# A change to a kernel

A Trainium2 kernel in raw Bass. Each change is traced through the code before it is run; then its result is given, and at the end why.

## The inputs

From the reference program:

~~~python
kernel_name = 'mk_lm_tower_d4_tok_ids1024_r4_bbac9d'
~~~

The reference program's inputs, by name, type and shape:

~~~text
x: int32 [8, 256]
L0_tok_weight: float32 [50257, 256]
L0_attn_ln1_g: float32 [256]
L0_attn_ln1_b: float32 [256]
L0_attn_ln2_g: float32 [256]
L0_attn_ln2_b: float32 [256]
L0_attn_Wr: float32 [256, 256]
L0_attn_Ww: float32 [256, 256]
L0_attn_Wk: float32 [256, 256]
L0_attn_Wv: float32 [256, 256]
L0_attn_Wo: float32 [256, 256]
L0_attn_time_decay: float32 [256]
L0_attn_time_first: float32 [256]
L0_attn_Wkey: float32 [1024, 256]
L0_attn_Wval: float32 [256, 1024]
L0_attn_Wrec: float32 [256, 256]
L0_ffn_gate_w: float32 [8, 256]
L0_ffn_w1: float32 [8, 256, 256]
L0_ffn_w2: float32 [8, 256, 256]
L0_ffn_w3: float32 [8, 256, 256]
L0_ffn_sw1: float32 [256, 256]
L0_ffn_sw2: float32 [256, 256]
L0_ffn_sw3: float32 [256, 256]
L0_ffn_expert_bias: float32 [8]
L1_attn_c_attn_w: float32 [768, 256]
L1_attn_c_attn_b: float32 [768]
L1_attn_q2l_w: float32 [32, 16]
L1_attn_q2l_b: float32 [32]
L1_attn_kv2l_w: float32 [32, 16]
L1_attn_kv2l_b: float32 [32]
L1_attn_l2o_w: float32 [16, 32]
L1_attn_l2o_b: float32 [16]
L1_attn_wqk_w: float32 [32, 32]
L1_attn_wqk_b: float32 [32]
L1_attn_cproj_w: float32 [256, 256]
L1_attn_cproj_b: float32 [256]
L1_ffn_router_w: float32 [256, 8]
L1_ffn_w_in: float32 [8, 256, 256]
L1_ffn_b_in: float32 [8, 256]
L1_ffn_w_out: float32 [8, 256, 256]
L1_ffn_b_out: float32 [8, 256]
L2_attn_Wq: float32 [256, 256]
L2_attn_bq: float32 [256]
L2_attn_Wk: float32 [256, 256]
L2_attn_bk: float32 [256]
L2_attn_Wv: float32 [256, 256]
L2_attn_bv: float32 [256]
L2_attn_Wo: float32 [256, 256]
L2_attn_bo: float32 [256]
L2_attn_idx_k: int32 [40]
L2_ffn_w_g: float32 [8, 256]
L2_ffn_c_fc: float32 [8, 256, 1024]
L2_ffn_c_proj: float32 [8, 1024, 256]
L3_attn_Wq: float32 [256, 256]
L3_attn_bq: float32 [256]
L3_attn_Wk: float32 [256, 256]
L3_attn_bk: float32 [256]
L3_attn_Wv: float32 [256, 256]
L3_attn_bv: float32 [256]
L3_attn_Wo: float32 [256, 256]
L3_attn_bo: float32 [256]
L3_attn_decay_params: float32 [16, 2]
L3_attn_mix_weights: float32 [16, 2]
L3_ffn_w_gate: float32 [1024, 256]
L3_ffn_w_up: float32 [1024, 256]
L3_ffn_w_down: float32 [256, 1024]
~~~

## The kernel

This version passes the check below. Parts that the changes do not touch are left out, as marked.

~~~python
from contextlib import ExitStack
import numpy as np
import concourse.bass as bass
from concourse import mybir
F32 = mybir.dt.float32
BF16 = mybir.dt.bfloat16
I32 = mybir.dt.int32
U32 = mybir.dt.uint32
ALU = mybir.AluOpType
# ... lines 10 to 15 stand in the diff
B = 8
S = 256
ST = S // P
T = B * S
NT = T // P
LN_EPS = 1e-5
ROUND = 1.5 * 2.0 ** 23
class Shared:
    pass
class Signals:
    def __init__(self, nc):
        self.nc, self.held = nc, []
    def __call__(self, name):
        self.held.append(self.nc.alloc_semaphore(name))
        return self.held[-1]
    def __enter__(self):
        return self
    def __exit__(self, *failed):
        if not failed[0]:
            self.nc.clear_and_free_semaphores(self.held)
            self.nc.all_engine_barrier()
        return False
def bc(ap, shape):
    return ap.unsqueeze(1).broadcast_to(shape)
def row_ap(vec, parts=P):
    return vec.partition_broadcast(parts)
def col_ap(vec):
    return vec.rearrange("(c p) -> p c", p=P)
def kxn(w):
    return w.rearrange("(c p) n -> p c n", p=P)
def normed(v, src, out, stats, mv, rstd, var_sem, rstd_sem, count):
    for t in range(ST):
        v.bn_stats(stats[:, t, :], src(t))
    v.drain()
    for t in range(ST):
        v.bn_aggr(mv[:, t, :], stats[:, t, :])
    v.drain()
    v.tensor_scalar(mv[:, :, 1:2], mv[:, :, 1:2], LN_EPS, None, ALU.add).then_inc(var_sem, 1)
    v.wait_ge(rstd_sem, count)
    for t in range(ST):
        v.tensor_scalar(out[:, t, :], src(t), mv[:, t, 0:1], rstd[:, t, 0:1], ALU.subtract, ALU.mult)
    v.drain()
def rstd_of(g, sh, mv, rstd, var_sem, rstd_sem, count):
    g.wait_ge(var_sem, count)
    g.tensor_tensor(rstd[:], mv[:, :, 1:2], sh.minus_half[:], ALU.pow).then_inc(rstd_sem, 1)
def turn(pe, out, src, ident):
    for c in range(DC):
        for t in range(ST):
            last = pe.transpose(out[:, c, t * P:(t + 1) * P], src[:, t, c * P:(c + 1) * P], ident)
    return last
def project(pe, out, w, xT, m0, m=P):
    chunks = xT.shape[1]
    for c in range(chunks):
        last = pe.matmul(out, w[:, c, m0:m0 + m], xT[:, c, :], start=(c == 0), stop=(c == chunks - 1))
    return last
def project_rows(pe, out, xT, w, t):
    chunks = xT.shape[1]
    for c in range(chunks):
        last = pe.matmul(out, xT[:, c, t * P:(t + 1) * P], w[:, c, :], start=(c == 0), stop=(c == chunks - 1))
    return last
def setup_constants(nc, ctx, sh):
    sb = lambda name, shape, dt=F32: ctx.enter_context(nc.sbuf_tensor(name, shape, dt))
    sh.h = sb("h", [P, NT, D])
    sh.ident = sb("ident", [P, P])
    sh.identb = sb("identb", [P, P], BF16)
    sh.ones = sb("ones", [P, P])
    sh.above = sb("above", [P, P])
    sh.minus_half = sb("minus_half", [P, ST, 1])
    filled = nc.alloc_semaphore("filled")
    with nc.Block() as block:
        @block.gpsimd
        def _(g):
            g.memset(sh.ident[:], 0.0)
            g.memset(sh.identb[:], 0.0)
            g.memset(sh.ones[:], 1.0)
            g.memset(sh.above[:], 1.0)
            g.memset(sh.minus_half[:], -0.5)
            g.drain().then_inc(filled, 1)
            g.wait_ge(filled, 1)
            for m in (sh.ident, sh.identb):
# ... lines 96 to 811 left out
H = 16
# ... lines 813 to 920 left out
def attention_weights(nc, ctx, name, kind):
# ... lines 922 to 934 left out
    if kind == "sparse":
# ... lines 936 to 942 left out
def load_attention(sp, wt, kind, w, cleared, came):
# ... lines 944 to 983 left out
    if kind == "sparse":
# ... lines 985 to 987 left out
def attention(nc, sh, name, kind, wt, results, shared=False, masks=None, ternary=None):
    latent, sparse, decayed = kind == "latent", kind == "sparse", kind == "decay"
# ... lines 990 to 994 left out
    LATE = 0 if sparse else 1
    PICK_HEADS = (5, 7, 8, 9, 10)
    ACT_COPIES = [not sparse or h >= 7 for h in range(H)]
    with ExitStack() as ctx, Signals(nc) as signals:
# ... lines 999 to 1053 left out
        if sparse:
# ... lines 1055 to 1085 left out
        with nc.Block() as block:
# ... lines 1087 to 1098 left out
            def _(g):
# ... lines 1100 to 1116 left out
                if sparse:
# ... lines 1118 to 1153 left out
            def _(pe):
# ... lines 1155 to 1161 left out
                def first_scores(b, p):
                    pe.wait_ge(z["qq_ready" if latent else "q_ready"], b + 1)
                    if sparse:
# ... lines 1165 to 1167 left out
                    scores(b, p, 0)
                def turn_probs(b, h):
                    pe.wait_ge(z["exp_ready"], b * H + h + 1)
                    for t in range(ST):
                        for kb in range(KEYS[t] // P):
                            at = t * P if kb == 0 else S + (t * P if not latent else 0)
                            last = pe.transpose(Bk[:, h % 2, at:at + P], pr[h % 2][:, SCOL[t] + kb * P:SCOL[t] + (kb + 1) * P],
                                                sh.ident[:])
                    last.then_inc(z["pT_ps"], 1)
                def values(b, p, h):
                    pe.wait_ge(copies[h], b * ACT_COPIES.count(ACT_COPIES[h]) + copied_before[h] + 1)
                    c, r, odd = head_rows(h)
                    out = c_ps[r:r + GROUP_ROWS, c, :]
                    for kb in range(ST):
                        v_ = vl[p][:, kb, h, :] if latent else (ve, vo)[odd][p][:, kb, h // 2, :, :].rearrange("p a d -> p (a d)")
                        q0 = S - P if latent and kb else 0
                        last = pe.matmul(out[:, q0:S], v_, prT[h % 2][:, kb * S:kb * S + S - q0],
                                         start=(kb == 0 and (latent or not odd)),
                                         stop=(kb == ST - 1 and (latent or odd == 1)))
                    if h == H - 1:
                        last.then_inc(z["o_ps"], 1)
                def prepare(b, p, step):
                    if step == 4:
                        pe.wait_ge(z["xn_ready"], b + 1)
                        turn(pe, D0, xn, sh.ident[:]).then_inc(z["turned"], 1)
                        if sparse:
                            for c in range(DC):
                                for t in range(ST):
                                    last = pe.matmul(D1[:, c, 0:SAMPLES], xn[:, t, c * P:(c + 1) * P], pick[:, t, :],
                                                     start=(t == 0), stop=(t == ST - 1))
                            last.then_inc(z["xs_ps"], 1)
                    if step == 5:
                        pe.wait_ge(z["xT_ready"], b + 1)
                        for c in range(DC):
                            last = project(pe, (D1 if latent else C1)[:, c, :], Wq, xT, c * P)
                        last.then_inc(z["q_ps"], 1)
                    if step == (5 if latent else 6):
                        for c in range(DC):
                            last = project(pe, D0[:, c, :], Wk, xT, c * P)
                        last.then_inc(z["k_ps"], 1)
                    if latent:
                        whole = chunks4(Dk)
                        if step == 6:
                            pe.wait_ge(z["q_ready"], b + 1)
                            for c in range(DC):
                                last = project(pe, D1[:, c, :], Wv, xT, c * P)
                            last.then_inc(z["v_ps"], 1)
                        for at, src, stat, ready, done in (
                                (7, qf, bd_q, ("k_ready", "vf_ready"), "ql_ps"), (8, kf, bd_k, ("ql_ready",), "kl_ps"),
                                (10, ql, rot, ("vl_ready",), "rq_ps"), (11, kl, rot, ("qsin_ready",), "rk_ps"),
                                (12, qr, bd_qk, ("qr_ready", "ksin_ready"), "qk_ps")):
                            if step == at:
                                for n in ready:
                                    pe.wait_ge(z[n], b + 1)
                                for j in range(4):
                                    blocks = stat in (bd_q, bd_k)
                                    last = pe.matmul(whole[:, j, :], stat[:, j % 2, :] if blocks else stat[:],
                                                     src[:, j // 2 if blocks else j, :], start=True, stop=True)
                                last.then_inc(z[done], 1)
                        if step == 9:
                            pe.wait_ge(z["kl_ready"], b + 1)
                            for t in range(ST):
                                for c in range(DC):
                                    last = pe.matmul(Dk[:, t, c * D:(c + 1) * D], vf[:, c, t * P:(t + 1) * P], bd_kv[:],
                                                     start=True, stop=True)
                            last.then_inc(z["vl_ps"], 1)
                        return
                    if step == 7:
                        if sparse:
                            pe.wait_ge(z["xs_ready"], b + 1)
                        for t in range(ST):
                            last = project_rows(pe, D1[:, t, :], xT, Wv, t)
                        last.then_inc(z["v_ps"], 1)
                    if sparse and step == 8:
                        pe.wait_ge(z["q_ready"], b + 1)
                        pe.wait_ge(z["qo_ready"], b + 1)
                        for c in range(DC):
                            project(pe, C1[:, c, 0:SAMPLES], Wk, xsT, c * P)
                        for c in range(DC):
                            for k in range(DC):
# ... lines 1248 to 1255 stand in the diff
                            pe.wait_ge(z["ss_read"], b * ST + 1)
                        else:
                            pe.wait_ge(z["k_ready"], b + 1)
                        for c in range(DC):
                            out = (Dk[:, 0, :], C[:, 1, :])[c] if t == 0 else (Dk[:, 1, :], Dk[:, 0, :])[c]
# ... lines 1261 to 1267 stand in the diff
                        last.then_inc(z["m_ps"], 1)
                def tail(b, p, step):
                    if step == LATE:
                        pe.wait_ge(z["rwide_ready"], b + 1)
                        for t in range(ST):
                            for c in range(CC):
                                last = pe.transpose(chunks4(Dk)[:, c, t * P:(t + 1) * P],
                                                    rwide[:, t, :, :].rearrange("p h v -> p (h v)")[:, c * P:(c + 1) * P],
                                                    sh.ident[:])
                        last.then_inc(z["r_ps"], 1)
                    if sparse and step == LATE:
                        pe.wait_ge(z["rows_ready"], b + 1)
                        for c in range(DC):
                            last = pe.matmul(D1[:, c, :], headsel[:, c * P:(c + 1) * P], mrow[p][:], start=True, stop=True)
                        last.then_inc(z["kept_ps"], 1)
                    if latent and step == LATE + 2:
                        pe.wait_ge(z["ctx_ready"], b + 1)
                        for c in range(DC):
                            for j in range(2):
                                last = pe.matmul(D0[:, c, :], bd_o[:, j, :], cT[:, 2 * c + j, :], start=(j == 0),
                                                 stop=(j == 1))
                        last.then_inc(z["y_ps"], 1)
                    if step == LATE + 3:
                        pe.wait_ge(z["y_ready" if latent else "ctx_ready"], b + 1)
                        for t in range(ST):
                            last = project_rows(pe, (D1 if latent else C1)[:, t, :], yT if latent else cT, Wo, t)
                        last.then_inc(z["out_ps"], 1)
                def sequence(b, p, before, after):
                    for h in range(H):
                        turn_probs(b, h)
                        if h + 2 < H:
                            scores(b, p, h + 2)
                        elif after and h + 2 == H:
                            first_scores(b + 1, 1 - p)
                        elif after:
                            scores(b + 1, 1 - p, 1)
                        if h >= 1:
                            if h == 1 and before:
                                pe.wait_ge(z["ctx_read"], b)
                            values(b, p, h - 1)
                        elif before:
                            values(b - 1, 1 - p, H - 1)
                        if before:
                            tail(b - 1, 1 - p, h)
                        if after:
                            if h == 5 and before:
                                pe.wait_ge(z["out_read"], b)
                            prepare(b + 1, 1 - p, h)
                        if ternary and not before and h == 12:
                            ternary.add_partitions(pe, sh.ones[:], C1[:, 0, 0:3])
                def first():
                    if sparse:
                        pe.wait_ge(z["pick_ready"], 1)
                    for step in range(H):
                        prepare(0, 0, step)
                    first_scores(0, 0)
                    scores(0, 0, 1)
                def last():
                    values(B - 1, 1, H - 1)
                    for step in range(H):
                        tail(B - 1, 1, step)
                walk(pe, first, sequence, last)
            @block.scalar
            def _(a):
                def exps(b, p, h):
                    a.wait_ge(z["neg_ready"], b * H + h + 1)
                    for t in range(ST):
                        cols = slice(SCOL[t], SCOL[t] + KEYS[t])
                        src = sm[h % 2][:, cols] if latent or decayed else A[:, h % 2, cols]
                        a.activation(pr[h % 2][:, cols], src, ACT.Exp, bias=negmax[:, h, t:t + 1],
                                     accum_out=rsum[p][:, t, h:h + 1])
                    a.drain().then_inc(z["exp_ready"], 1)
                def copy_turned(b, h):
                    a.wait_ge(z["pT_ps"], b * H + h + 1)
                    a.copy(prT[h % 2][:], Bk[:, h % 2, 0:SW]).then_inc(z["pT_ready_a"], 1)
                def prepare(b, p, step):
                    if step == 4:
                        a.wait_ge(z["turned"], b + 1)
                        if sparse:
                            for c in range(DC):
# ... lines 1348 to 1369 left out
                    if step == 5:
                        a.wait_ge(z["q_ps"], b + 1)
                        for i, q in enumerate((qe[p],) if sparse else (qe[p], qo[p])):
# ... lines 1373 to 1375 left out
                        if sparse:
# ... lines 1377 to 1385 left out
                    if sparse and step == 8:
# ... lines 1387 to 1422 left out
            def _(v):
# ... lines 1424 to 1435 left out
                            v.tensor_reduce(negmax[:, h, t:t + 1], src[:, SCOL[t]:SCOL[t] + KEYS[t]], AXX, ALU.max, negate=True)
                        v.drain().then_inc(z["neg_ready"], 1)
                    else:
                        v.tensor_reduce(negmax[:, h, :], src.rearrange("p (t k) -> p t k", t=ST), AXX, ALU.max,
                                        negate=True).then_inc(z["neg_ready"], 1)
                def copy_turned(b, h):
                    v.wait_ge(z["pT_ps"], b * H + h + 1)
                    v.tensor_copy(prT[h % 2][:], Bk[:, h % 2, 0:SW]).then_inc(z["pT_ready_v"], 1)
                def sum_samples(b, t):
                    v.wait_ge(z["ss_ps"], b * ST + t + 1)
                    for c in range(DC):
                        bank = (Dk[:, 0, :], C[:, 1, :])[c] if t == 0 else (Dk[:, 1, :], Dk[:, 0, :])[c]
                        src = bank[:, 0:8 * SAMPLES].rearrange("p (h u) -> p h u", u=SAMPLES)
                        v.tensor_reduce(smax[:, t, 8 * c:8 * c + 8], src, AXX, ALU.max)
                        v.tensor_reduce(ssum[:, t, 8 * c:8 * c + 8], src, AXX, ALU.add)
                    v.drain().then_inc(z["ss_read"], 1)
                def combine(b, p, k):
                    rows = lambda t: sh.h[:, ds(b * ST + t, 1), :]
                    if k == 0 and shared:
                        v.wait_ge(z[f"shared{p}"], b * 8 + (16 - 8 * p))
                        v.tensor_tensor(sh.h[:, ds(b * ST, ST), :], sh.h[:, ds(b * ST, ST), :], from_shared[p][:], ALU.add)
                        v.drain()
                    if k == 0:
                        each = 16 * K * ST
                        v.wait_ge(z[f"gathered{p}"], b * (each // 2) + (each - each // 2 * p))
                    for t in range(ST):
                        v.scalar_tensor_tensor(rows(t), gathered[p][:, k * ST + t:k * ST + t + 1, :],
                                               sh.weight[:, ds(b * ST + k * NT + t, 1)], rows(t), ALU.mult, ALU.add)
                    if k == K - 1:
                        v.drain().then_inc(z["added"], 1)
                    else:
                        v.drain()
                def prepare(b, p, step):
                    if step < K:
                        combine(b, p, step)
                    if step == 2:
                        for t in range(ST):
                            v.bn_stats(stats[:, t, :], sh.h[:, ds(b * ST + t, 1), :])
                        v.drain()
                        for t in range(ST):
                            v.bn_aggr(mv[:, t, :], stats[:, t, :])
                        v.drain()
                        v.tensor_scalar(mv[:, :, 1:2], mv[:, :, 1:2], LN_EPS, None, ALU.add).then_inc(z["var"], 1)
                    if step == 3:
                        v.wait_ge(z["rst"], b + 1)
                        for t in range(ST):
                            v.tensor_scalar(xn[:, t, :], sh.h[:, ds(b * ST + t, 1), :], mv[:, t, 0:1], rstd[:, t, 0:1],
                                            ALU.subtract, ALU.mult)
                        v.drain().then_inc(z["xn_ready"], 1)
                    if step == 7:
                        v.tensor_tensor(sh.h[:, ds(b * ST, ST), :], sh.h[:, ds(b * ST, ST), :], bc(bo[:], [P, ST, D]), ALU.add)
                        v.drain()
                    if latent:
                        if step == 10:
                            v.wait_ge(z["vl_ps"], b + 1)
                            v.tensor_tensor(vl[p][:].rearrange("p t h l -> p (t h) l"),
                                            Dk[:].rearrange("p a (h l) -> p (a h) l", l=LAT),
                                            bc(bl_v[:], [P, ST * H, LAT]), ALU.add).then_inc(z["vl_ready"], 1)
                        if step == 11:
                            v.wait_ge(z["rq_ps"], b + 1)
                            v.tensor_tensor(t2[:], chunks4(Dk), bc(sin[:], [P, 4, S]), ALU.mult).then_inc(z["qsin_ready"], 1)
                        if step == 12:
                            v.wait_ge(z["rk_ps"], b + 1)
                            v.tensor_tensor(kr[p][:], chunks4(Dk), bc(sin[:], [P, 4, S]), ALU.mult).then_inc(z["ksin_ready"], 1)
                            v.drain()
                        if step == 13:
                            v.wait_ge(z["kcos_ready"], b + 1)
                            v.tensor_tensor(kr[p][:], kr[p][:], t1[:], ALU.add).then_inc(z["kr_ready"], 1)
                        return
                    if sparse and step == 6:
                        v.wait_ge(z["q_ready"], b + 1)
                        for c in range(DC):
                            last = v.tensor_scalar(qo[p][:, c, :], C1[:, c, :], parity[:, 1:2], bqp[:, 1, c:c + 1],
                                                   ALU.mult, ALU.add)
                        last.then_inc(z["qo_ready"], 1)
                    if step == 8:
                        v.wait_ge(z["v_ps"], b + 1)
                        for i, dst in enumerate((ve[p], vo[p])):
                            for t in range(ST):
                                v.tensor_tensor(dst[:, t, :, i, :], D1[:, t, :].rearrange("p (n a d) -> p n a d", a=2, d=HD)[:, :, i, :],
# ... lines 1516 to 1535 stand in the diff
                def pick_queries(p, h):
                    if h in PICK_HEADS:
                        v.max(best8[:], mwork[:])
                        v.drain()
                        v.match_replace(mwork[:], best8[:], mwork[:], NEG)
                        v.drain()
                    if h == PICK_HEADS[-1]:
                        v.tensor_scalar(mrow[p][:], mwork[:], NEG, None, ALU.is_equal)
                        v.drain().then_inc(z["rows_ready"], 1)
                def reciprocals(b, p):
                    v.wait_ge(z["exp_ready"], b * H + H)
                    v.reciprocal(rden[:], rsum[p][:]).then_inc(z["rden_ready"], 1)
                def tail(b, p, step):
                    if step == LATE + 1:
                        v.wait_ge(z["r_ps"], b + 1)
                        v.wait_ge(z["ctx_read"], b + 1)
                        v.tensor_tensor(cT[:], ctx_raw[:], chunks4(Dk)[:, 0:CC, :], ALU.mult)
                        if not sparse:
                            v.drain().then_inc(z["ctx_ready"], 1)
                    if sparse and step == LATE + 2:
                        v.wait_ge(z["kept_ps"], b + 1)
                        for c in range(DC):
                            v.tensor_scalar(mpart[:, c, :], D1[:, c, :], meanT[p][:, 1, c:c + 1], meanT[p][:, 0, c:c + 1],
                                            ALU.mult, ALU.add)
                        v.drain()
                        v.tensor_tensor(cT[:], cT[:], D1, ALU.mult)
                        v.drain()
                        v.tensor_tensor(cT[:], cT[:], mpart[:], ALU.add)
                        v.drain().then_inc(z["ctx_ready"], 1)
                    if step == LATE + 4:
                        v.wait_ge(z["out_ps"], b + 1)
                        v.tensor_tensor(sh.h[:, ds(b * ST, ST), :], sh.h[:, ds(b * ST, ST), :], D1 if latent else C1, ALU.add)
                        v.drain().then_inc(z["out_read"], 1)
                def sequence(b, p, before, after):
                    for h in range(H):
                        if h + 1 < H:
# ... lines 1572 to 1578 stand in the diff
                        if sparse:
                            pick_queries(p, h)
                        if before:
# ... lines 1582 to 1587 stand in the diff
                            if h == 13:
                                ternary.means(v, C1[:, 0, 0:3])
                        if ternary and not after and 4 <= h < 13:
                            ternary.quantise(v, h - 4)
                def first():
                    if latent:
                        v.wait_ge(z["consts"], 1)
                    else:
                        for i in range(2):
                            v.tensor_scalar(bqp[:, i, :], bq[:], parity[:, i:i + 1], None, ALU.mult)
                        for t in (*ve, *vo):
                            v.memset(t[:], 0.0)
                        if sparse:
                            v.tensor_scalar(bqs[:], bq[:], float(HD) ** -0.5, None, ALU.mult)
                        v.drain().then_inc(z["bqp_ready"], 1)
                    if sparse:
                        v.wait_ge(z["iotas"], 1)
                        v.tensor_copy(idx_f[:], idx_i[:])
                        v.drain()
                        v.tensor_scalar(neg_i[:], idx_f[:], 0.0, float(S), ALU.is_lt, ALU.mult)
                        v.drain()
                        v.tensor_tensor(idx_f[:], idx_f[:], neg_i[:], ALU.add)
                        v.drain()
                        v.tensor_scalar(idx_f[:], idx_f[:], 0.0, float(S - 1), ALU.max, ALU.min)
                        v.drain()
                        for t in range(ST):
                            v.tensor_scalar(pick[:, t, :], idx_f[:], tok[:, t:t + 1], None, ALU.is_equal)
                        v.drain().then_inc(z["pick_ready"], 1)
                    for step in range(H):
                        prepare(0, 0, step)
                    row_max(0, 0)
                def last():
                    for step in range(H):
                        tail(B - 1, 1, step)
                walk(v, first, sequence, last)
def capacity_experts(nc, sh, buf, obuf, c_fc, c_proj, masks, decay_params, mix_weights):
    F = c_fc.shape[2] // DC
    FC = F // P
    CB = CAP // P
    HALF = CAP // 2
    GB = 3
    GROUPS = 2 * FC
    with ExitStack() as ctx, Signals(nc) as signals:
        sb = lambda n, shape, dt=F32: ctx.enter_context(nc.sbuf_tensor("x2_" + n, shape, dt))
        ps = lambda n, shape, dt=F32: ctx.enter_context(nc.psum_tensor("x2_" + n, shape, dt))
        sem = lambda n: signals("x2_" + n)
        wf = [sb(f"wf{p}", [P, DC, F]) for p in range(2)]
        wp = [sb(f"wp{p}", [P, FC, D]) for p in range(2)]
        xin = [sb(f"xin{p}", [P, CB, D]) for p in range(2)]
        xT = [sb(f"xT{p}", [P, DC, CAP]) for p in range(2)]
        hT = sb("hT", [P, FC, CAP])
        r = [sb(f"r{i}", [P, HALF]) for i in range(GB)]
        y = [sb(f"y{p}", [P, CB, D]) for p in range(2)]
        p_t = [ps(f"p_t{c}", [P, 4, P]) for c in range(DC + 1)]
        p_g = [ps(f"p_g{i}", [P, 512]) for i in range(GB)]
        p_o = [ps(f"p_o{i}", [P, D]) for i in range(2)]
        x_in, wf_in, wp_in, stored = ([sem(f"{n}{p}") for p in range(2)] for n in ("x_in", "wf_in", "wp_in", "stored"))
        turned, xT_ready, g_ready, relu_ready, h_ready, o_ready, y_ready = (
            sem(n) for n in ("turned", "xT_ready", "g_ready", "relu_ready", "h_ready", "o_ready", "y_ready"))
        sent = sem("sent")
        decays = DecayMasks(nc, ctx, signals, masks, decay_params, mix_weights)
        rows = lambda m, e: m[ds(e * CAP, CAP), :].rearrange("(p t) d -> p t d", t=CB)
        with nc.Block() as block:
            @block.sync
            def _(sp):
                def load_x(e, p):
                    sp.dma_start(xin[p][:], rows(buf, e)).then_inc(x_in[p], 16)
                def load(e, p):
                    sp.dma_start(wf[p][:].rearrange("p c n -> p (c n)"), c_fc[ds(e, 1), :, :].rearrange("a p n -> (a p) n")
                                 ).then_inc(wf_in[p], 16)
                    sp.dma_start(wp[p][:].rearrange("p c n -> p (c n)"), c_proj[ds(e, 1), :, :].rearrange("a p n -> (a p) n")
                                 ).then_inc(wp_in[p], 16)
                decays.sync(sp)
                for p in range(2):
                    load(p, p)
                sp.wait_ge(sent, 16 * KT)
                for p in range(2):
                    load_x(p, p)
                with sp.Fori(1, E // 2) as k:
                    for p in range(2):
# ... lines 1668 to 1915 left out
def tower(nc, a, out):
    buf = nc.dram_tensor("slots", (SLOTS + K * T, D), F32).ap()
    obuf = nc.dram_tensor("slot_results", (SLOTS, D), F32).ap()
    with ExitStack() as ctx:
# ... lines 1920 to 1935 left out
        with ExitStack() as outer:
            w = {n: a["L2_attn_" + n] for n in ("Wq", "bq", "Wk", "bk", "Wv", "bv", "Wo", "bo", "idx_k")}
            w["parity"] = a["parity"]
            wt = attention_weights(nc, outer, "a2", "sparse")
            with ExitStack() as moe:
                sh.xn_all = xn_all(moe, 1)
                route(nc, sh, "r1", a["L1_ffn_router_w"], "softmax", (wt, "sparse", w))
                expert_tiles(nc, sh, "x1", buf, obuf, a["L1_ffn_experts"], ROUTED_TILES, False, a["L1_ffn_b_out"])
            attention(nc, sh, "a2", "sparse", wt, obuf)
# ... lines 1945 to 2006 left out
~~~

## The check

Each version is built for the chip and then run in the instruction-level simulator with its race detector on. The run must end, and the outputs must be finite and agree with the reference within bounds. A version can fail by a data race, a semaphore race, a deadlock, NaN or inf, wrong values, a read of memory that it has not written, or a refusal by the build. The simulator fills memory that was never written with NaN and refuses most reads of bytes that still belong to an earlier tile.

## Change 1, to the kernel above

~~~diff
--- before.py
+++ after.py
@@ -10,6 +10,7 @@
 ACT = mybir.ActivationFunctionType
 AXX = mybir.AxisListType.X
 ds = bass.ds
+STAGES = 8
 P = 128
 D = 256
 DC = D // P
@@ -1248,8 +1249,8 @@
                                 last = pe.matmul(C1[:, c, 64:65], Wv[:, k, c * P:(c + 1) * P], xsum[:, k:k + 1],
                                                  start=(k == 0), stop=(k == DC - 1))
                         last.then_inc(z["ks_ps"], 1)
-                    if sparse and step in (10, 11):
-                        t = step - 10
+                    if sparse and step in (11, 12):
+                        t = step - 11
                         pe.wait_ge(z["kd_ready"], b + 1)
                         pe.wait_ge(z["v_ready"], b + 1)
                         if t:
@@ -1261,7 +1262,7 @@
                             last = pe.matmul(out[:, 0:8 * SAMPLES], qs[:, c, t * P:(t + 1) * P],
                                              kd[:, c, :, :].rearrange("p h u -> p (h u)"), start=True, stop=True)
                         last.then_inc(z["ss_ps"], 1)
-                    if sparse and step == 13:
+                    if sparse and step == 14:
                         pe.wait_ge(z["stand_ready"], b + 1)
                         for t in range(ST):
                             last = pe.transpose(D1[0:H, 0, t * P:(t + 1) * P], smax[:, t, :], sh.ident[:])
@@ -1516,20 +1517,20 @@
                                                 bv[:].rearrange("p (n a d) -> p n a d", a=2, d=HD)[:, :, i, :], ALU.add)
                         v.drain().then_inc(z["v_ready"], 1)
                     if sparse:
-                        if step == 9:
+                        if step == 10:
                             v.wait_ge(z["ks_ready"], b + 1)
                             for c in range(DC):
                                 v.tensor_tensor(kd[:, c, :, :], bc(ksT[:, c, :], [P, 8, SAMPLES]),
                                                 own[:].unsqueeze(2).broadcast_to([P, 8, SAMPLES]), ALU.mult)
                             v.tensor_scalar(meanT[p][:, 1, :], meanT[p][:, 0, :], -1.0, None, ALU.mult)
                             v.drain().then_inc(z["kd_ready"], 1)
-                        if step == 11:
+                        if step == 12:
                             sum_samples(b, 0)
-                        if step == 12:
+                        if step == 13:
                             sum_samples(b, 1)
                             v.scalar_tensor_tensor(smax[:], ssum[:], -1.0 / SAMPLES, smax[:], ALU.mult, ALU.add)
                             v.drain().then_inc(z["stand_ready"], 1)
-                        if step == 14:
+                        if step == 15:
                             v.wait_ge(z["m_ps"], b + 1)
                             v.tensor_copy(mwork[:], D1[0:H, 0, :])
                             v.drain()
@@ -1572,7 +1573,7 @@
                             row_max(b, h + 1)
                         elif after:
                             row_max(b + 1, 0)
-                        if h == H - 1:
+                        if h == H - 1 and not sparse:
                             reciprocals(b, p)
                         if not ACT_COPIES[h]:
                             copy_turned(b, h)
@@ -1582,6 +1583,8 @@
                             tail(b - 1, 1 - p, h)
                         if after:
                             prepare(b + 1, 1 - p, h)
+                        if h == H - 1 and sparse:
+                            reciprocals(b, p)
                         if ternary and not before:
                             if h in (7, 9, 11):
                                 ternary.add_up(v, (h - 7) // 2)
~~~

### Trace

1. The hunks in order.
 - A module constant `STAGES = 8` is added, and no printed line uses it.
 - PE `prepare`: the sample scores move from steps 10, 11 to 11, 12, with `t = step - 11`. They touch `Dk[:, 0, :]`, `C[:, 1, :]`, `Dk[:, 1, :]`, `kd`, `qs`, `ss_ps`.
 - PE: the transpose of `smax` into `D1[0:H, 0, ...]`, with `m_ps`, moves from 13 to 14.
 - VectorE: the `kd` build moves 9 to 10, `sum_samples` moves 11, 12 to 12, 13, and the copy of `D1` into `mwork` moves 14 to 15.
 - VectorE `sequence`: for sparse, `reciprocals` at h = 15 moves from before `copy_turned` to after `prepare`.

2. `STAGES` against other names: `ST`, `S` and `NT` are distinct and nothing printed reads it. It is inert.

3. Are all moved steps still executed? `first` runs `for step in range(H)` with H = 16, so steps 0 to 15 run. In `sequence`, `prepare(b + 1, 1 - p, h)` also covers h = 15. VectorE step 15, the highest, is reached. `t` is 0 at step 11 and 1 at step 12, as before.

4. Counts. Per b, `kd_ready` rises 1, `ss_ps` 2, `ss_read` 2, `stand_ready` 1, `m_ps` 1. For b = 0, t = 1 waits `ss_read` >= 1. For b = 3 it waits >= 7, reached after the first sum of b = 3. For b = 7 it waits >= 15. No increment moved to another semaphore.

5. Does the prologue deadlock? PE reaches step 11 and waits `kd_ready` >= 1. VectorE at step 10 waits `ks_ready`, which rests on PE step 8 (`ks_ps`) and ScalarE's step 8, whose body is left out. PE has issued step 8. PE step 12 waits `ss_read` >= 1, given by VectorE step 12 after PE step 11's `ss_ps`. VectorE step 13 needs PE step 12. PE step 14 needs `stand_ready` from step 13, and VectorE step 15 needs `m_ps` from step 14. The chain only goes forward.

6. Does the steady sequence deadlock? VectorE at h = 12 first does `row_max(b, 13)`, whose scores PE issues at h = 11 ahead of `prepare(…, 11)`. PE step 12 then waits on VectorE h = 12, which also needs `ss_ps` from PE step 11, already issued. VectorE h = 13 needs scores 14, issued at PE h = 12 before its step 12. At h = 14 `row_max(b, 15)` needs scores 15 from PE h = 13. PE h = 14 calls `first_scores(b + 1, …)` and then step 14, which needs `stand_ready` from VectorE h = 13. VectorE h = 15 needs the new first scores and `m_ps`, both from PE h = 14. The sparse lines in `first_scores` are left out; the printed wait there is `q_ready`, from earlier steps.

7. Does the moved `reciprocals` close a cycle? It waits `exp_ready` >= b * 16 + 16. That exp needs `neg_ready` from `row_max(b, 15)`, done at VectorE h = 14. Before it, VectorE h = 15 now waits `m_ps` from PE h = 14. PE h = 14 needs exp 14, copies for head 13 and `stand_ready`, none of which needs `rden_ready` in the printed lines. No cycle appears.

8. PSUM aliasing. `chunks4(Dk)` covers four chunks of S columns, 1024 fp32, so two banks. The declarations are left out; the uses suggest `D0` and `D1` are the halves of `Dk`, and `C1` is the second half of `C`. The rest assumes that overlap, the worse case.

9. Step 11 writes the first `Dk` half and `C[:, 1, :]`. Are earlier readers finished? `D0` held k at step 6; the t = 0 branch waits `k_ready`. `C1` held the `ks` results of step 8; `kd_ready` follows VectorE's wait on `ks_ready`. `D1` held v, read at VectorE step 8 before `v_ready`, which PE awaits. At t = 1, `ss_read` follows the drained reads of t = 0. Closed.

10. Step 14 writes `D1`, which t = 1's scores used. `stand_ready` comes after `sum_samples(b, 1)`, drained. Closed.

11. The sharpest question: VectorE's `v.tensor_copy(mwork[:], D1[0:H, 0, :])` now happens at h = 15. Can PE overwrite `D1` early in the next trip? At h = 0 of the next sequence PE runs `tail(…, 0)`, since `LATE` is 0 for sparse. It transposes `rwide` into `chunks4(Dk)` and then writes `D1` with `headsel`. `rows_ready` gives nothing: it comes from `pick_queries` at h = 10, before the copy. The first wait is `rwide_ready`. `rwide` carries the reciprocal denominators, whose signal is `rden_ready` on `v.reciprocal`. In the old position the reciprocal at h = 15 followed the step 14 copy. In the new position it still follows `prepare(…, 15)`, where the copy is followed by `v.drain()`. Thus copy, reciprocal, `rden_ready`, `rwide_ready`, PE write. The producer of `rwide` is left out, but it needs this trip's `rden`. The order survives because the reciprocal moved too.

12. After the prologue no tail runs in the first sequence. The next `D1` write is at h = 4, behind `xn_ready` from VectorE step 3 of that sequence, later on VectorE's FIFO queue than the drained copy.

13. `mwork` lifetime: the last read for the old b is `mrow[p]` at h = 10, drained; the write comes at h = 15, and the next pick at h = 5 of the next trip follows on the same engine.

14. `kd`, `smax`, `qs`: the next `kd` write at step 10 follows VectorE's earlier wait on `ss_ps`; `smax` is rewritten after VectorE waited `m_ps`. `qs` is rewritten only after a later `q_ps`, which PE issues after its reads; the Trainium skill says TensorE matmuls complete in program order. `meanT[1 - p][:, 1, :]` for the next batch is written at step 10, while the tail reads `meanT` of the old batch at h = 2.

15. Final sequence: `after` is false, so only the reciprocal runs late, and `last` tails wait `rwide_ready`. Latent and decay kinds keep `reciprocals` in place through `not sparse`.

16. Forecast: no fault found. The riskiest access is the `D1` read at VectorE step 15 against PE's tail at the next h = 0. It is closed by `if h == H - 1 and sparse: reciprocals(b, p)` following `prepare`. What remains is the unprinted `rwide` producer and the sparse lines of `first_scores`.

Verdict before the run: it passes the check (chance of passing: 90 in 100).

### Result

The version passed the check.

## Why change 1 passed

A near version failed with a data race:

~~~text
PsumBankConflict: PSUM bank conflict (core 0): PE WRITE(a2_D) and the earlier DVE READ(a2_D) both use PSUM bank 5, partitions 0-31, and nothing orders them: the earlier instruction is DVE instruction #1356 and engine PE is only synchronized with DVE instructions through #1355.
Prior Instruction I-7125 : DVE TensorCopy wait:S[a2_m_ps]>=2 out=[dt.float32@a2_mwork_set:[[256, 16], [1, 256]]] in=[dt.float32@a2_D_set+512:[[1024, 16], [1, 256]]] 
[cut]
~~~

From that version to this one:

~~~diff
--- before.py
+++ after.py
@@ -1574,5 +1574,5 @@
                         elif after:
                             row_max(b + 1, 0)
-                        if h == H - 1:
+                        if h == H - 1 and not sparse:
                             reciprocals(b, p)
                         if not ACT_COPIES[h]:
@@ -1584,4 +1584,6 @@
                         if after:
                             prepare(b + 1, 1 - p, h)
+                        if h == H - 1 and sparse:
+                            reciprocals(b, p)
                         if ternary and not before:
                             if h in (7, 9, 11):
~~~

The place that could most easily have broken is the VectorE read `v.tensor_copy(mwork[:], D1[0:H, 0, :])`, which now runs at step 15, the last of the sequence. In the next sequence PE starts `tail(b - 1, 1 - p, h)` at h = 0 and transposes into `chunks4(Dk)`, then writes `D1`. PE waits there on `rwide_ready` and `rows_ready`; `rows_ready` was raised at h = 10, before the copy.

What keeps it right is `if h == H - 1 and sparse: reciprocals(b, p)` after `prepare`. Its `rden_ready` increment now follows the copy and its `v.drain()`, so the `rwide_ready` that likely descends from it (the producer is left out) covers the read.

The near version kept `if h == H - 1: reciprocals(b, p)` ahead of `prepare`. Its message names a PE write to `a2_D` against the DVE TensorCopy into `a2_mwork`, waiting `a2_m_ps` >= 2, on bank 5, with PE synchronized only through #1355 while the copy is #1356. The `m_ps` value 2 is the copy for batch 1, in the first sequence. The PE instruction is not named; it is likely the next h = 0 tail. The rule, that a pair on two engines in one bank and one 32-partition quadrant must be ordered, is in the message and the Trainium skill's PSUM page.

On a chip. No chip run of this version is shown, and a pass in the simulator leaves that open.

The trace in hindsight. The forecast was right. Step 11 decided it: it followed the step 15 copy to the next trip's tail and closed it by the moved reciprocal, which the near version's message confirms.

Step 12's "The next `D1` write is at h = 4" holds for the first sequence, which the step speaks of: there PE writes `D0` by `turn` and then `D1[:, c, 0:SAMPLES]`. In a sequence with `before` the tail's h = 0 write comes first.

Step 8 rested on left-out declarations, and steps 6, 11 and 16 on the unprinted `first_scores` lines and `rwide` producer. The pass settles, in the simulator, the doubts about deadlock and that producer.

To carry over. When a PSUM read moves later in a software-pipelined sequence, check which signal the other engine's next write to that bank waits on, and that this signal descends, directly or through another engine, from an increment after the moved read on the reading engine, made on a compute instruction, or on or behind a drain or a wait that covers the read.
